# A change to a kernel

A Trainium2 kernel in raw Bass. Each change is traced through the code before it is run; then its result is given, and at the end why.

## The inputs

From the reference program:

~~~python
kernel_name = 'mk_recurrent_d2_jaxref_r8_8f3f67'
~~~

The reference program's inputs, by name, type and shape:

~~~text
L0_attn_w: float32 [4, 512, 128]
L0_attn_Wq: float32 [128, 128]
L0_attn_Wk: float32 [128, 128]
L0_attn_Wv: float32 [128, 128]
L0_attn_Wr: float32 [128, 128]
L0_attn_u_bias: float32 [16, 8]
L0_attn_v_bias: float32 [16, 8]
L0_ffn_w_gate: int32 [384, 128]
L0_ffn_w_up: int32 [384, 128]
L0_ffn_w_down: int32 [128, 384]
L1_attn_Wqkv: float32 [384, 128]
L1_attn_bqkv: float32 [384]
L1_attn_Wproj: float32 [128, 128]
L1_attn_bproj: float32 [128]
L1_ffn_Wr: float32 [128, 8]
L1_ffn_Wi: float32 [8, 128, 128]
L1_ffn_Wo: float32 [8, 128, 128]
~~~

## The kernel

This version passes the check below. Parts that the changes do not touch are left out, as marked.

~~~python
from contextlib import ExitStack
import numpy as np
import concourse.bass as bass
from concourse import mybir
from concourse.alu_op_type import AluOpType as ALU
ACT = mybir.ActivationFunctionType
AX = mybir.AxisListType
F32 = mybir.dt.float32
BF16 = mybir.dt.bfloat16
F16 = mybir.dt.float16
I32 = mybir.dt.int32
P = 128
NB, L, D = 4, 512, 128
H, DH = 16, 8
TPB = L // P
T = NB * TPB
HID = 384
E_CNT, TOPK = 8, 2
SCALE = 1.0 / float(np.sqrt(np.float32(DH)))
DEQ = 1.0 / 127.0
# ... lines 21 to 24 left out
SPLITS = 3
SLOTS = 2 * SPLITS - 1
VW = SPLITS * (DH + 1)
ROWS = SPLITS * SPLITS * DH
# ... lines 29 to 34 left out
MOE_DVE = 4
def tables():
# ... lines 37 to 42 left out
    turn = f * (key - (L - 1))
# ... lines 44 to 47 left out
    rot = np.stack([np.concatenate([cos_t[:, c:c + L // 2], sin_t[:, c:c + L // 2]], 1) for c in (0, L // 2)], 1)
# ... lines 49 to 69 left out
def build(nc, w, Wq, Wk, Wv, Wr, u_bias, v_bias, w_gate, w_up, w_down,
          Wqkv, bqkv, Wproj, bproj, Wr1, Wi, Wo, c_small, c_waves, c_rot, c_mask, out):
    ctx = ExitStack()
    with ctx:
# ... lines 74 to 84 left out
        xnT = sb("xnT", [P, NB * L + 1])
# ... lines 86 to 99 left out
        rot = sb("rot", [P, 2, L])
        mask = sb("mask", [P, TPB, WIDE])
        ub_col = sb("ub_col", [P, 1])
        vb_col = sb("vb_col", [P, 1])
        ub_row = sb("ub_row", [P, D])
        b_row = sb("b_row", [P, QKVR + D])
        arena = sb("arena", [P, 3 * NB * SPLITS * L // 2])
        parts = arena[:, :].bitcast(BF16).rearrange("p (a b s n) -> p a b s n", a=3, b=NB, s=SPLITS)
        qkv = arena[:, 0:T * QKVR].rearrange("p (t c) -> p t c", t=T)
        rest = sb("rest", [P, 2, L])
        v_parts = sb("v_parts", [P, T, H, VW], BF16)
# ... lines 111 to 120 left out
        o_all = sb("o_all", [P, T, H, DH + 1])
        qu_st = sb("qu_st", [ROWS, 2, L], BF16)
        qv_st = sb("qv_st", [ROWS, 2, L], BF16)
        k_st = sb("k_st", [ROWS, 2, L], BF16)
        wr_st = sb("wr_st", [ROWS, H, 2 * D], BF16)
        work = sb("work", [P, 7680])
        def area(at, *shape):
            n = int(np.prod(shape))
# ... lines 129 to 140 stand in the diff
        def B(i):
            return bank[i // 2][:, i % 2, :]
        in_x = [sem(f"in_x{i}") for i in range(2)]
        in_w0, in_wint, in_w1, in_small, in_tab, in_bias, in_b1 = (
            sem(n) for n in ("in_w0", "in_wint", "in_w1", "in_small", "in_tab", "in_bias", "in_b1"))
        block = ctx.enter_context(nc.Block())
        S = {}
# ... lines 148 to 150 left out
            return S[name]
        names = ["cast", "g_sum", "norm_in", "norm", "reach_in", "reach", "sigma", "v_split", "hi_done", "dve_self", "sd", "xn_ready", "turned_a", "evac_v", "evac_a", "proj", "part1", "part_done",
                 "scr", "wr_done", "init", "tok", "vt", "qk", "neg", "gu", "th", "hT", "down", "th2", "ffn_ready",
                 "g_done", "g_rot", "g_ready", "scored", "maxed", "shifted", "exped", "merged", "turned", "evaced",
# ... lines 155 to 161 stand in the diff
        ld = [sem(f"ld{i}") for i in range(2)]
        ldqv = [sem(f"ldqv{i}") for i in range(2)]
        ld_wr = sem("ld_wr")
        xr = w.rearrange("b (i p) c -> p (b i) c", p=P)
# ... lines 166 to 171 stand in the diff
            else:
                eng.wait_ge(S["evac_a"], act_fills.index(f) + 1)
        prod0 = area(0, T, D)
# ... lines 175 to 181 stand in the diff
        w16 = w_nat[:, WG:WG + 3, :].rearrange("p a c -> p (a c)").bitcast(F16)
        v_all = o_all[:, :, :, :].rearrange("p t h d -> p (t h d)")[:, 0:T * D].rearrange("p (t c) -> p t c", t=T)
        def group(a, i):
            return a[:, i::TPB]
        e1d = work[:, 0:H * T]
        e1 = work[:, 256:256 + H * T]
        den = area(512, T, H)
        num = area(768, TPB, NB, D)
        sc = area(2816, TPB, NB, NB * H)
        pr = area(3840, TPB, NB, NB * H)
        smax = area(4864, TPB, NB * H)
        ssum = area(5120, TPB, NB * H)
        gate = area(5376, TPB, NB, E_CNT)
        rank = area(5504, TPB, NB * E_CNT)
        rsum = area(5632, TPB, NB)
        lg = area(5648, TPB, NB, E_CNT)
        gt = area(5776, NB, E_CNT * E_CNT)
        eq = area(6032, NB, E_CNT * E_CNT)
        gated = area(6288, 2, (E_CNT - MOE_DVE) * D)
        offset = sb("offset", [P, T])
# ... lines 202 to 227 left out
        def _(sp):
            sp.dma_start(x[:, 0:8, :], xr[:, 0:8, :]).then_inc(in_x[0], 16)
            sp.dma_start(w_nat[:, WQ, :], Wq).then_inc(in_w0, 16)
            sp.dma_start(w_nat[:, WV, :], Wv).then_inc(in_w0, 16)
            sp.dma_start(w_nat[:, WK, :], Wk).then_inc(in_w0, 16)
            sp.dma_start(wr_nat[:, 0, :], Wr).then_inc(in_w0, 16)
            sp.dma_start(x[:, 8:16, :], xr[:, 8:16, :]).then_inc(in_x[1], 16)
            sp.dma_start(waves[:, :, :], c_waves).then_inc(in_tab, 16)
            sp.dma_start(rot[:, :, :], c_rot).then_inc(in_tab, 16)
            sp.dma_start(mask[:, :, :], c_mask).then_inc(in_tab, 16)
            sp.dma_start(w_nat[:, WI:WI + E_CNT, :], Wi.rearrange("e d h -> d e h")).then_inc(in_w1, 16)
            sp.dma_start(w_nat[:, WP, :], Wproj).then_inc(in_w1, 16)
            sp.dma_start(w_nat[:, WQKV:WQKV + 3, :], Wqkv.rearrange("(k p) c -> p k c", p=P)).then_inc(in_w1, 16)
            sp.dma_start(wT[:, WBLOCKS * D:], Wr1).then_inc(in_w1, 16)
            sp.dma_start(wo1[:, :, :], Wo.rearrange("e h d -> h e d")).then_inc(in_w1, 16)
            def piece(scr, h, b, lo, hi):
                at = scr[b, h:h + 1] if isinstance(h, int) else scr[b, bass.ds(h, 1)]
                return at[:, :, lo:hi].rearrange("a d s n -> (a d) s n")
            def load_qv(h, b, base):
                if base is not None:
                    sp.wait_ge(S["g_done"], base)
                for r in range(SPLITS):
                    rows = slice(r * SPLITS * DH, (r + 1) * SPLITS * DH)
                    sp.dma_start(qv_st[rows, b % 2, :], piece(qv_parts, h, b, 0, 3)).then_inc(ldqv[b % 2], 16)
            def load_quk(h, b, base):
                if base is not None:
                    sp.wait_ge(S["scored"], base)
                for r in range(SPLITS):
                    rows = slice(r * SPLITS * DH, (r + 1) * SPLITS * DH)
                    sp.dma_start(qu_st[rows, b % 2, :], piece(qu_parts, h, b, 0, 3)).then_inc(ld[b % 2], 16)
                    sp.dma_start(k_st[rows, b % 2, :], piece(k_parts, h, b, r, r + 3)).then_inc(ld[b % 2], 16)
            sp.wait_ge(S["wr_split"], 1)
            for s in range(SLOTS):
# ... lines 261 to 267 stand in the diff
                             parts[:, 2, b, 0:SPLITS - 1]).then_inc(S["scr"], 16)
            sp.wait_ge(S["wr_done"], 16 * SLOTS)
            for r in range(SPLITS):
                rows = slice(r * SPLITS * DH, (r + 1) * SPLITS * DH)
                sp.dma_start(wr_st[rows, :, :].rearrange("a h n -> a (h n)"),
                             wr_parts[:, r:r + 3].rearrange("d s h n -> d s (h n)")).then_inc(ld_wr, 16)
            sp.wait_ge(S["v_out"], T)
            sp.dma_start(v_next[0:P - 1, :, :], v_all[1:P, :, :]).then_inc(S["v_moved"], 16)
            sp.dma_start(v_next[P - 1:P, 0:T - 1, :], v_all[0:1, 1:T, :]).then_inc(S["v_moved"], 16)
            sp.dma_start(v_next[P - 1:P, T - 1, :], v_all[0:1, 0, :]).then_inc(S["v_moved"], 16)
            sp.wait_ge(S["scr"], 16 * NB * 4)
# ... lines 279 to 282 left out
            with sp.Fori(1, H) as h:
# ... lines 284 to 290 left out
            for i in range(TPB):
                sp.wait_ge(S["fin"], i + 1)
                sp.dma_start(group(outr, i), group(x, i)).then_inc(S["stored"], 16)
            sp.wait_ge(S["stored"], 16 * TPB)
        @block.gpsimd
        def _(pool):
            pool.memset(eps_col[:, :], EPS).then_inc(S["init"], 1)
            pool.memset(b_row[:, 3 * D:QKVR], 0.0).then_inc(S["init"], 1)
            pool.memset(xnT[:, NB * L:], 0.0).then_inc(S["init"], 1)
            pool.memset(ones[:, :], 1.0).then_inc(S["init"], 1)
            pool.memset(v_parts[:, :, :, DH:DH + 1], 1.0).then_inc(S["init"], 1)
            pool.memset(v_parts[:, :, :, 2 * DH + 1:2 * DH + 2], 0.0).then_inc(S["init"], 1)
            pool.memset(v_parts[:, :, :, 3 * DH + 2:], 0.0).then_inc(S["init"], 1)
# ... lines 304 to 306 left out
            def done(ins):
                order[0] += 1
                ins.then_inc(S["pool_order"], 1)
                pool.wait_ge(S["pool_order"], order[0])
            pool.wait_ge(in_w0, 64)
            pair = wr_nat[:, 0, :].rearrange("p (k two) -> p k two", two=2)
            swap = wr_nat[:, 1, :].rearrange("p (k two) -> p k two", two=2)
            pool.wait_ge(S["norm_in"], 2)
            pool.tensor_copy(swap[:, :, 0], pair[:, :, 1]).then_inc(S["swap"], 1)
            pool.tensor_copy(swap[:, :, 1], pair[:, :, 0]).then_inc(S["swap"], 1)
            pool.wait_ge(S["swap"], 2)
            both = wr_nat[:, :, :].rearrange("p a c -> p (a c)")
            done(pool.tensor_copy(wr_s[:, 0, :], both))
            done(pool.tensor_tensor(both, both, wr_s[:, 0, :], ALU.subtract))
            done(pool.tensor_copy(wr_s[:, 1, :], both))
            pool.tensor_tensor(wr_s[:, 2, :], both, wr_s[:, 1, :], ALU.subtract).then_inc(S["wr_split"], 1)
# ... lines 323 to 328 stand in the diff
            zero = ones_rows
            done(pool.memset(bias_rows, 0.0))
            done(pool.memset(zero, 0.0))
            for k in range(SPLITS):
                zeros = zero[:, 0:1].to_broadcast([P, BIASES])
                done(pool.tensor_tensor(bias_split[k], b_row[:, :], zeros, ALU.add))
                if k < SPLITS - 1:
                    done(pool.tensor_tensor(b_row[:, :], b_row[:, :], bias_split[k], ALU.subtract))
# ... lines 337 to 359 stand in the diff
                    pool.wait_ge(S["scored"], free)
                cols = slice(half * 256, half * 256 + 256)
                pool.tensor_tensor(g_sum[:, half, :], turned_g[:, half, 0:256], turned_g[:, half, 256:512],
                                   ALU.add).then_inc(S["g_sum"], 1)
                pool.tensor_tensor(g_sb[:, par, 0, cols], turned_g[:, half, 0:256], turned_g[:, half, 256:512],
                                   ALU.add).then_inc(S["g_sum"], 1)
                pool.wait_ge(S["g_sum"], 2 * n + 2)
                pool.tensor_tensor(g_sb[:, par, 1, cols], g_sum[:, half, :], g_sb[:, par, 0, cols],
                                   ALU.subtract).then_inc(S["g_ready"], 1)
            def merge(U, i):
                pool.wait_ge(S["exped"], U + 1)
                cols = slice(i * P, i * P + P)
                pool.tensor_tensor(prob[:, i, cols], prob[:, i, cols], prob[:, i, L:WIDE],
                                   ALU.add).then_inc(S["merged"], 1)
            def head(h, first, last):
                for b in range(NB):
                    for i in range(TPB):
                        ahead = {1: 1, 3: 2}.get(i)
                        if ahead and not (last and b + ahead >= NB):
# ... lines 379 to 385 stand in the diff
            rotate(2, 1, 0, None)
            head(0, True, False)
            with pool.Fori(1, H - 1) as h:
                head(h, False, False)
# ... lines 390 to 392 left out
            for i in range(TPB):
                if i == 2:
                    pool.wait_ge(S["den"], 1)
                    for j in (2, 3):
                        f = group(ffn, j).rearrange("p n (h d) -> p n h d", h=H)
                        pool.tensor_tensor(f, f, group(den, j).unsqueeze(3).to_broadcast([P, NB, H, DH]), ALU.mult)\
                            .then_inc(S["gate_over"], 1)
                pool.tensor_tensor(num[:, i].rearrange("p n (h d) -> p n h d", h=H),
                                   group(v_next, i).rearrange("p n (h d) -> p n h d", h=H),
                                   group(e1v, i).unsqueeze(3).to_broadcast([P, NB, H, DH]), ALU.mult).then_inc(S["next_share"], 1)
# ... lines 403 to 413 left out
            def expert_sums(i, tiles):
                for n in tiles:
                    k = NB * i + n
                    half = 2 * D
                    tmp = gated[:, k % 2, :]
                    pool.wait_ge(S["gated"], k + 1)
                    done(pool.tensor_tensor(tmp[:, 0:half], tmp[:, 0:half], tmp[:, half:2 * half], ALU.add))
                    pool.tensor_tensor(num[:, i, n, :], tmp[:, 0:D], tmp[:, D:2 * D], ALU.add).then_inc(S["moe_part"], 1)
                if tiles[-1] == NB - 1:
                    pool.wait_ge(S["moe_part"], NB * i + NB)
                    pool.wait_ge(S["moe_own"], NB * i + NB)
                    pool.tensor_tensor(group(moe, i), group(moe, i), num[:, i], ALU.add).then_inc(S["moes"], 1)
# ... lines 426 to 443 left out
        def _(act):
            act.dma_start(small[:, :], c_small).then_inc(in_small, 16)
            act.dma_start(vb_col[:, :], v_bias.rearrange("h (d o) -> (h d) o", o=1)).then_inc(in_bias, 16)
            act.dma_start(ub_col[:, :], u_bias.rearrange("h (d o) -> (h d) o", o=1)).then_inc(in_bias, 16)
# ... lines 448 to 453 left out
            act.activation(norms[:, :], norms[:, :], ACT.Sqrt).then_inc(S["norm"], 1)
            act.wait_ge(S["aggr"], T)
            act.activation(rstd[:, :], mean_var[:, :, 1], ACT.Sqrt, bias=eps_col[:, 0:1]).then_inc(S["sd"], 1)
            for f in act_fills:
# ... lines 458 to 468 stand in the diff
                src = B(2 * b + (kind == 2))
                if kind < 2:
                    act.activation(parts[:, kind, b, 0, :], src, ACT.Identity,
                                   bias=(vb_col, ub_col)[kind][:, 0:1]).then_inc(S["part1"], 1)
                else:
# ... lines 474 to 480 stand in the diff
                part1(n)
                part2(n - 1)
            part2(3 * NB - 1)
            for k in range(2):
                act.wait_ge(S["turned_w"], k + 1)
                act.activation(wT[:, (k + 1) * L:(k + 2) * L], B(k), ACT.Copy).then_inc(S["evac_w"], 1)
            act.wait_ge(S["evac_w"], 2)
            act.activation(w16, wT[:, WG * D:(WG + 6) * D], ACT.Copy).then_inc(S["w16"], 1)
# ... lines 489 to 495 stand in the diff
            def gate_tanh(j):
                act.wait_ge(S["gu"], j + 1)
                if j >= 3:
                    act.wait_ge(S["hT"], j - 2)
                act.activation(th[:, j % 3, :], B(2 * (j % 3)), ACT.Tanh, scale=DEQ / 2).then_inc(S["th"], 1)
            def out_tanh(b):
# ... lines 502 to 508 stand in the diff
                    out_tanh(j // 3 - 1)
            out_tanh(NB - 1)
            def high_half(U, u, first):
                act.wait_ge(S["turned"], U + 1)
                if not first:
                    act.wait_ge(S["pvd"], U - 3)
                act.activation(probT[:, u % 4, 0, :], B(4 + u % 2), ACT.Copy, scale=P_TOP).then_inc(S["hi_done"], 1)
            def head(h, first):
                for b in range(NB):
                    for i in range(TPB):
# ... lines 519 to 525 left out
                        bias = shift[:, h, u:u + 1] if isinstance(h, int) else shift[:, bass.ds(h, 1), u:u + 1]
                        act.activation(prob[:, i, :], s_sb[:, i, :], ACT.Exp, bias=bias,
                                       scale=scale_in[:, 0:1]).then_inc(S["exped"], 1)
# ... lines 529 to 536 left out
            act.activation(e1, e1d, ACT.Copy, scale=P_TOP).then_inc(S["e1"], 1)
            for n in range(2):
                act.wait_ge(S["wcd"], n + 1)
                act.activation(wc[:, 4 * n:4 * n + 4, :].rearrange("p e c -> p (e c)"), B(n), ACT.Copy).then_inc(S["wcb"], 1)
# ... lines 541 to 546 left out
            def normed(i):
                act.wait_ge(S["offset"], min(i, 2) + 1)
                for t in range(i, T, TPB):
                    act.activation(xn[:, t, :], x[:, t, :], ACT.Identity, scale=rstd[:, t:t + 1],
                                   bias=offset[:, t:t + 1]).then_inc(S["xn2"], 1)
            def xnT_out(i):
                act.wait_ge(S["turned_b"], i + 1)
                act.activation(group(xnT[:, 0:NB * L].rearrange("p (t c) -> p t c", c=P), i),
                               B(i % 2).rearrange("p (n c) -> p n c", c=P), ACT.Copy).then_inc(S["evac_b"], 1)
            def qkv_out(i):
                for n in range(NB):
                    k = NB * i + n
                    act.wait_ge(S["qkvd"], k + 1)
                    act.activation(qkv[:, TPB * n + i, :], B(2 + k % 2)[:, 0:QKVR], ACT.Copy).then_inc(S["qkvb"], 1)
# ... lines 561 to 563 left out
            def score_exp(i):
                act.wait_ge(S["pmax"], i + 1)
                act.activation(pr[:, i], sc[:, i], ACT.Exp, scale=SCALE).then_inc(S["pexp"], 1)
            def gate_experts(i, tiles):
                act.wait_ge(S["gate"], i + 1)
                for n in tiles:
                    k = NB * i + n
                    act.wait_ge(S["moed"], k + 1)
                    if k >= 2:
                        act.wait_ge(S["moe_part"], k - 1)
                    for e in range(MOE_DVE, E_CNT):
                        at = (e - MOE_DVE) * D
                        ins = act.activation(gated[:, k % 2, at:at + D], moe_bank(k)[:, 1, at:at + D], ACT.Copy,
                                             scale=gate[:, i, n, e:e + 1])
                    ins.then_inc(S["gated"], 1)
            def attnT_out(i):
                act.wait_ge(S["attnT"], i + 1)
                act.activation(attnT[:, i * L:(i + 1) * L], B(0), ACT.Copy).then_inc(S["attnTs"], 1)
            def moe_tanh(i):
                act.wait_ge(S["moes"], i + 1)
                act.activation(th_moe[:, i, :].rearrange("p (n c) -> p n c", n=NB), group(moe, i), ACT.Tanh,
                               scale=0.5).then_inc(S["gth"], 1)
# ... lines 586 to 621 left out
        def _(dve):
# ... lines 623 to 636 left out
            for t in range(T):
                dve.wait_ge(S["dve_self"], t + 1)
                dve.bn_aggr(mean_var[:, t, :], stats[:, t, :]).then_inc(S["aggr"], 1)
            dve.wait_ge(S["sd"], 1)
            link(dve.reciprocal(rstd[:, :], rstd[:, :]))
            for t in range(T):
                dve.tensor_scalar(xn[:, t, :], x[:, t, :], mean_var[:, t, 0:1], rstd[:, t:t + 1],
                                  ALU.subtract, ALU.mult).then_inc(S["xn_ready"], 1)
            dve.wait_ge(in_bias, 48)
            dve.wait_ge(S["norm"], 1)
            link(dve.scalar_tensor_tensor(out=reach[:, :], in0=vb_col[:, :], scalar=-1.0, in1=vb_col[:, :],
                                          op0=ALU.mult, op1=ALU.max))
            link(dve.scalar_tensor_tensor(out=reach[:, :], in0=norms[:, 0:1], scalar=float(np.sqrt(D)), in1=reach[:, :],
                                          op0=ALU.mult, op1=ALU.add))
            dve.tensor_tensor(reach[:, :], reach[:, :], norms[:, 1:2], ALU.mult).then_inc(S["reach_in"], 1)
            def fill_out(f):
                dve.wait_ge(S["turned_a"], f + 1)
                dve.tensor_copy(xnT[:, (f - 1) * L:f * L], B(f)).then_inc(S["evac_v"], 1)
            fill_out(dve_fills[0])
            dve.wait_ge(S["reach"], 1)
            link(dve.tensor_scalar(sigma[:, :], B(7)[:, 0:1], 4.0, 1.0 / G_TOP, ALU.max, ALU.mult))
            link(dve.tensor_scalar(scale_in[:, :], sigma[:, :], SCALE, None, ALU.mult))
            link(dve.tensor_scalar(scale_neg[:, :], sigma[:, :], -SCALE, None, ALU.mult))
            link(dve.reciprocal(sigma[:, :], sigma[:, :]))
            link(dve.tensor_scalar(ub_row[:, :], ub_row[:, :], sigma[:, 0:1], None, ALU.mult))
            link(dve.tensor_tensor(ub_col[:, :], ub_col[:, :], sigma[:, :], ALU.mult))
            link(dve.tensor_tensor(vb_col[:, :], vb_col[:, :], sigma[:, :], ALU.mult))
            dve.wait_ge(S["evac_a"], 1)
# ... lines 665 to 682 stand in the diff
                dve.tensor_copy(q_u[:, t % 2, :], bank_t[:, 0:D]).then_inc(S["q_u"], 1)
                dve.wait_ge(S["q_u"], t + 1)
                dve.tensor_tensor(prod0[:, t, :], bank_t[:, 2 * D:3 * D], q_u[:, t % 2, :], ALU.mult).then_inc(S["neg"], 1)
            dve.wait_ge(S["neg"], T)
            link(dve.tensor_reduce(s_next, prod0.rearrange("p t (h d) -> p (t h) d", d=DH), AX.X, ALU.add))
            dve.wait_ge(in_small, 16)
            link(dve.tensor_scalar(s_next, s_next, scale_neg[:, 0:1], None, ALU.mult))
# ... lines 690 to 695 stand in the diff
                dve.wait_ge(S["th"], j + 1)
                dve.scalar_tensor_tensor(out=hg[j % 3], in0=th[:, j % 3, :], scalar=1.0, in1=B(2 * (j % 3)),
                                         op0=ALU.add, op1=ALU.mult).then_inc(S["hg"], 1)
            def hidden_up(j):
                b = j // 3
                if b >= 2:
                    dve.wait_ge(S["down"], b - 1)
                dve.wait_ge(S["hg"], j + 1)
                dve.tensor_tensor(hidden[b % 2][:, j % 3, :], B(2 * (j % 3) + 1), hg[j % 3], ALU.mult).then_inc(S["hT"], 1)
# ... lines 705 to 726 stand in the diff
                src = B(7)[:, 0:4 * VW].rearrange("p (i s d) -> p i d s", i=4, s=SPLITS)
                if not isinstance(h, int):
                    dst = dst.rearrange("p i a d -> p i (a d)")
                dve.tensor_reduce(dst, src, AX.X, ALU.add).then_inc(S["o_evac"], 1)
            def low_half(U, u):
                dve.wait_ge(S["hi_done"], U + 1)
                dve.scalar_tensor_tensor(out=probT[:, u % 4, 1, :], in0=B(4 + u % 2), scalar=P_TOP, in1=probT[:, u % 4, 0, :],
                                         op0=ALU.mult, op1=ALU.subtract).then_inc(S["evaced"], 1)
            def head(h, first, last):
                for b in range(NB):
                    for i in range(TPB):
                        u = 4 * b + i
                        U = h * 16 + u
                        par = u % 2
                        if i in (0, 2) and not (last and b == NB - 1):
                            rotate(h * 8 + 2 * (b + 1) + i // 2, i // 2, False)
# ... lines 743 to 750 left out
                        dve.memset(pace[:, par:par + 1], 0.0)
                        dve.tensor_tensor_reduce(s_sb[:, i, :], bank[par][:, :, :].rearrange("p a c -> p (a c)")[:, 0:WIDE],
                                                 mask[:, i, :], 1.0, -3e38, ALU.add, ALU.max,
                                                 peak[:, par:par + 1]).then_inc(S["maxed"], 1)
# ... lines 755 to 757 left out
                        if isinstance(h, int):
                            dst, oth = shift[:, h, u:u + 1], neg_s[:, h, u:u + 1]
                        else:
                            dst = shift[:, bass.ds(h, 1), u:u + 1].rearrange("p a c -> p (a c)")
# ... lines 762 to 770 stand in the diff
            head(H - 1, False, True)
            for back in range(LOW_LAG, 0, -1):
                if back == TPB - 1:
                    o_evacuate(H - 1, NB - 2, H * 4 - 2)
# ... lines 775 to 782 left out
            link(dve.tensor_tensor(e1d, shift[:, :, :].rearrange("p h t -> p (h t)"),
                                   neg_s[:, :, :].rearrange("p h t -> p (h t)"), ALU.subtract))
# ... lines 785 to 787 left out
            link(dve.tensor_tensor(den, o_all[:, :, :, DH], e1.rearrange("p (h t) -> p t h", h=H), ALU.add))
            dve.reciprocal(den, den).then_inc(S["den"], 1)
            dve.wait_ge(S["den"], 1)
            def heads(a):
                return a.rearrange("p n (h d) -> p n h d", h=H)
            def result0(pair, between=None):
# ... lines 794 to 804 left out
                for i in pair:
                    if g:
                        dve.wait_ge(S["gate_over"], i - 1)
# ... lines 808 to 825 left out
            def norm_factors(g):
# ... lines 827 to 831 left out
                dve.scalar_tensor_tensor(out=o, in0=m, scalar=-1.0, in1=r, op0=ALU.mult, op1=ALU.mult).then_inc(S["offset"], 1)
            def router(i):
# ... lines 834 to 858 left out
                dve.scalar_tensor_tensor(out=gate[:, i].rearrange("p t e -> p (t e)"), in0=rank[:, i],
                                         scalar=TOPK - 0.5, in1=lg[:, i].rearrange("p t e -> p (t e)"),
                                         op0=ALU.is_lt, op1=ALU.mult).then_inc(S["gate"], 1)
            def over_batches(a):
                return a.rearrange("p n (m h) -> p n h m", m=NB)
            def score_sums(k, i):
# ... lines 865 to 873 left out
                dve.tensor_tensor(four, four, m.unsqueeze(2).to_broadcast([P, NB, NB, H]), ALU.subtract).then_inc(S["pmax"], 1)
            def probabilities(i):
# ... lines 876 to 880 left out
                dve.tensor_tensor(four, four, m.unsqueeze(2).to_broadcast([P, NB, NB, H]), ALU.mult).then_inc(S["probs"], 1)
            def value_sums(k, i):
# ... lines 883 to 887 left out
                dve.tensor_reduce(group(attn, i), products[k % 2].rearrange("p (n m c) -> p n c m", n=NB, m=NB),
                                  AX.X, ALU.add).then_inc(S["product_used"], 1)
            def experts(i, tiles):
                step = {}
                for e in range(MOE_DVE):
                    for n in tiles:
                        k = NB * i + n
                        m = moe[:, TPB * n + i, :]
                        src = moe_bank(k)[:, 0, e * D:(e + 1) * D]
# ... lines 897 to 899 left out
                        else:
                            after(step[n])
                            ins = dve.scalar_tensor_tensor(out=m, in0=src, scalar=gate[:, i, n, e:e + 1], in1=m,
# ... lines 903 to 905 left out
                        else:
                            ins.then_inc(S["moe_own"], 1)
            def result1(i):
# ... lines 909 to 915 left out
                dve.tensor_tensor(group(x, i), group(x, i), m, ALU.add).then_inc(S["fin"], 1)
# ... lines 917 to 950 left out
        def _(pe):
# ... lines 952 to 954 left out
            for f in range(FILLS):
                if f:
                    pe.wait_ge(S["xn_ready"], 4 * f)
                for j in range(4):
                    src = xn[:, 4 * (f - 1) + j, :] if f else w_nat[:, j, :]
# ... lines 960 to 979 left out
            for k in range(2):
                pe.wait_ge(S["rest"], 2 + k)
                turn_weights(k, B(k))
            for t in range(T):
                b8 = B(2 + t % 6)
                if t < 6:
                    pe.wait_ge(S["rest"], (5, 6, 8, 9, 11, 12)[t])
                else:
                    pe.wait_ge(S["v_out"], t - 5)
                pe.matmul(b8[:, 0:D], ones[0:1, :], ub_row[0:1, :], start=True, stop=False)
                pe.matmul(b8[:, 0:D], xnT[:, t * P:(t + 1) * P], wT[:, WQ * D:(WQ + 1) * D], start=False, stop=True)
                pe.matmul(b8[:, D:2 * D], xnT[:, t * P:(t + 1) * P], wT[:, WV * D:(WV + 1) * D], start=True, stop=True)
                pe.matmul(b8[:, 2 * D:3 * D], xnT[:, t * P + 1:(t + 1) * P + 1], wT[:, WK * D:(WK + 1) * D],
                          start=True, stop=True).then_inc(S["tok"], 1)
            pe.wait_ge(in_w1, 80)
            for k in range(2, 5):
                if k == 4:
                    pe.wait_ge(S["evac_w"], 3)
# ... lines 998 to 1003 stand in the diff
                    pe.wait_ge(S["hT"], j - 2)
                for which, blk in ((0, k), (1, 3 + k)):
                    for part in range(2):
                        ins = pe.matmul(B(2 * k + which), w16[:, blk * D:(blk + 1) * D], x16[:, part, b * L:(b + 1) * L],
                                        start=(part == 0), stop=(part == 1))
# ... lines 1009 to 1019 stand in the diff
            pe.wait_ge(S["x_low"], NB)
            pe.wait_ge(S["v_out"], T)
# ... lines 1022 to 1038 stand in the diff
                main, extra = bank[par][:, 0, :], bank[par][:, 1, 0:P]
                qu = qu_st[:, spar, i * P:(i + 1) * P]
                pe.matmul(main, qu, k_st[:, spar, :], start=True, stop=False)
                pe.matmul(extra, qu, k_st[:, spar, i * P:(i + 1) * P], start=True, stop=False)
                edge = (i + 1) * P
                for n, (pg, pw) in enumerate(((0, 0), (0, 1), (1, 0))):
                    g_low = g_sb[:, spar, pg, i * P:(i + 1) * P]
                    g_up = g_sb[:, spar, pg, i * P + 1:(i + 1) * P + 1]
                    done = n == 2
                    pe.matmul(main[:, 0:edge], g_low, waves[:, 0, pw, 0:edge], start=False, stop=(done and edge == L))
                    if edge < L:
                        pe.matmul(main[:, edge:L], g_up, waves[:, 1, pw, edge:L], start=False, stop=done)
                    ins = pe.matmul(extra, g_up, waves[:, 1, pw, i * P:edge], start=False, stop=done)
                ins.then_inc(S["scored"], 1)
            def transpose(U, par, i, first):
# ... lines 1054 to 1073 left out
            def head(h, first, last):
                for b in range(NB):
                    for i in range(TPB):
# ... lines 1077 to 1079 left out
                        if ahead and not (last and b + ahead >= NB):
                            nb, nh = ((b + ahead) % NB, h + (b + ahead) // NB)
                            if i == 3:
                                pe.wait_ge(ldqv[nb % 2], 48 * (2 * nh + nb // 2 + 1))
                            turn(h * 8 + 2 * (b + ahead) + (i == 1), nh, nb % 2, int(i == 1), False)
                        if i == 0:
                            pe.wait_ge(S["g_ready"], h * 8 + 2 * b + 2)
                            pe.wait_ge(ld[b % 2], 96 * (2 * h + b // 2 + 1))
                        scores(U, u % 2, b % 2, i, first and u < 2)
                        if not (first and u < T_LAG):
                            transpose(U - T_LAG, (u - T_LAG) % 2, (u - T_LAG) % 4, first and u < T_LAG + 2)
                        if u >= V_LAG:
                            values(U - V_LAG, h, u - V_LAG, h * 4 + (u - V_LAG) // 4, first and u < V_LAG + 4)
# ... lines 1093 to 1107 stand in the diff
            head(H - 1, False, True)
            U = H * 16
            for k in range(V_LAG):
                u = 16 + k - V_LAG
# ... lines 1112 to 1140 left out
            def every_expert(i, tiles):
                for n in tiles:
                    k = NB * i + n
                    t = TPB * n + i
                    if k >= 3:
                        pe.wait_ge(S["moe_own"], k - 2)
                        pe.wait_ge(S["gated"], k - 2)
# ... lines 1148 to 1219 left out
~~~

## The check

Each version is built for the chip and then run in the instruction-level simulator with its race detector on. The run must end, and the outputs must be finite and agree with the reference within bounds. A version can fail by a data race, a semaphore race, a deadlock, NaN or inf, wrong values, a read of memory that it has not written, or a refusal by the build. The simulator fills memory that was never written with NaN and refuses most reads of bytes that still belong to an earlier tile.

## Change 1, to the kernel above

~~~diff
--- before.py
+++ after.py
@@ -129,12 +129,12 @@
             names = "abcd"[:len(shape)]
             return work[:, at:at + n].rearrange(f"p ({' '.join(names)}) -> p {' '.join(names)}",
                                                 **dict(zip(names, shape)))
-        turned_g = area(0, 2, L)
-        g_sum = area(1024, 2, L // 2)
+        turned_g = arena[:, 0:2 * L].rearrange("p (a n) -> p a n", a=2)
+        g_sum = arena[:, 2 * L:3 * L].rearrange("p (a n) -> p a n", a=2)
         s_sb = area(1536, 4, WIDE)
         prob = arena[:, 6656:6656 + 4 * WIDE].rearrange("p (a n) -> p a n", a=4)
         probT = area(4096, 4, L).bitcast(F16).rearrange("p a (s n) -> p a s n", s=2)
-        g_sb = area(6144, 2, 2 * L // 2 + 2).bitcast(F16).rearrange("p a (s n) -> p a s n", s=2)
+        g_sb = arena[:, 3 * L:5 * L + 4].bitcast(F16).rearrange("p (a s n) -> p a s n", a=2, s=2)
         peak = sb("peak", [P, 2])
         pace = sb("pace", [P, 2])
         bank = [ctx.enter_context(nc.psum_tensor(f"bank{i}", [P, 2, 512], F32)) for i in range(4)]
@@ -155,7 +155,7 @@
                  "pvd", "o_evac", "e1_in", "e1", "x2_ready", "sd2", "xn2", "turned_b", "evac_b", "qkvd", "qkvb",
                  "wcd", "wcb", "moed", "moes", "lmax", "lexp", "pmax", "pexp", "attn", "attnT", "attnTs", "pj",
                  "res", "gth", "fin", "stored", "pool_order", "bias_rows", "next_share", "product_used", "product", "probs",
-                 "den", "gate_over", "gated", "moe_own", "moe_part", "offset", "gate", "swap", "wr_split", "part2", "part3", "rest", "x_high", "x_low", "v_out", "v_moved", "aggr",
+                 "den", "gate_over", "gated", "moe_own", "moe_part", "offset", "gate", "swap", "wr_split", "part2", "part3_p", "part3_v", "v_rest", "v_two", "rest", "x_high", "x_low", "v_out", "v_moved", "aggr",
                  "turned_w", "evac_w", "w16", "q_u", "hg"]
         for n in names:
             s_(n)
@@ -166,6 +166,8 @@
         outr = out.rearrange("b (i p) c -> p (b i) c", p=P)
         FILLS = 5
         dve_fills, act_fills = (1, 3), (0, 2, 4)
+        def after_part3(eng, n):
+            eng.wait_ge(S["part3_v" if n % 2 else "part3_p"], n // 2 + 1)
         def after_fill(eng, f):
             if f in dve_fills:
                 eng.wait_ge(S["evac_v"], dve_fills.index(f) + 1)
@@ -175,7 +177,8 @@
         s_next = work[:, 2304:2560]
         th = area(2560, 3, L)
         q_u = area(2048, 2, D)
-        hg = [area(4096, L), area(4096 + L, L), rest[:, 0, :]]
+        hg = [area(4096, L), area(4096 + L, L), area(1536, L)]
+        rests = [rest[:, 0, :], rest[:, 1, :], area(4096, L), area(4096 + L, L), area(2560, L)]
         hidden = [area(5120, 3, L), area(0, 3, L)]
         th2 = area(6656, 2, L)
         x16 = xn[:, :, :].rearrange("p t c -> p (t c)").bitcast(F16).rearrange("p (s n) -> p s n", s=2)
@@ -261,7 +264,7 @@
                 sp.dma_start(wr_parts[:, s].rearrange("d h n -> h d n"), wr_s[:, s % 3, :]).then_inc(S["wr_done"], 16)
             for b in range(NB):
                 for kind, scr in enumerate((qv_parts, qu_parts, k_parts)):
-                    sp.wait_ge(S["part3"], 3 * b + kind + 1)
+                    after_part3(sp, 3 * b + kind)
                     sp.dma_start(scr[b].rearrange("h d s n -> (h d) s n")[:, 0:SPLITS],
                                  parts[:, kind, b]).then_inc(S["scr"], 16)
                 sp.dma_start(k_parts[b].rearrange("h d s n -> (h d) s n")[:, SPLITS:],
@@ -323,6 +326,34 @@
             pool.wait_ge(in_wint, 48)
             for k in range(3):
                 pool.tensor_copy(w_nat[:, WG + 3 * k:WG + 3 * k + 3, :], w_int[:, 3 * k:3 * k + 3, :]).then_inc(S["cast"], 1)
+            for n in range(0, 3 * NB, 2):
+                pool.wait_ge(S["part2"], n + 1)
+                pool.tensor_tensor(parts[:, n % 3, n // 3, 2, :], rests[n % 5], parts[:, n % 3, n // 3, 1, :],
+                                   ALU.subtract).then_inc(S["part3_p"], 1)
+            def value_rest(b):
+                pool.wait_ge(S["v_out"], TPB * b + TPB)
+                if b >= 2:
+                    pool.wait_ge(S["v_split"], b - 1)
+                pool.tensor_tensor(rest[:, b % 2, :].rearrange("p (t h d) -> p t h d", t=TPB, h=H),
+                                   v_all[:, TPB * b:TPB * b + TPB, :].rearrange("p t (h d) -> p t h d", h=H),
+                                   v_parts[:, TPB * b:TPB * b + TPB, :, 0:DH], ALU.subtract).then_inc(S["v_rest"], 1)
+            def value_third(b):
+                pool.wait_ge(S["v_two"], b + 1)
+                ts = slice(TPB * b, TPB * b + TPB)
+                at = 2 * (DH + 1)
+                pool.tensor_tensor(v_parts[:, ts, :, at:at + DH],
+                                   rest[:, b % 2, :].rearrange("p (t h d) -> p t h d", t=TPB, h=H),
+                                   v_parts[:, ts, :, DH + 1:2 * DH + 1], ALU.subtract).then_inc(S["v_split"], 1)
+            pool.wait_ge(S["part3_v"], 3 * NB // 2)
+            pool.wait_ge(S["part3_p"], 3 * NB // 2)
+            for b in range(NB):
+                cols = slice(b * L, (b + 1) * L)
+                pool.wait_ge(S["x_high"], b + 1)
+                pool.tensor_tensor(x16[:, 1, cols], xnT[:, cols], x16[:, 0, cols], ALU.subtract).then_inc(S["x_low"], 1)
+                value_rest(b)
+                if b:
+                    value_third(b - 1)
+            value_third(NB - 1)
             pool.wait_ge(in_b1, 32)
             pool.wait_ge(S["init"], 7)
             pool.wait_ge(S["cast"], 3)
@@ -337,23 +368,6 @@
                 row = slice(32 * k, 32 * k + 1)
                 done(pool.tensor_tensor(bias_rows[row, :], bias_split[k][row, :], zeros[row, :], ALU.add))
             pool.memset(ones_rows, 1.0).then_inc(S["bias_rows"], 1)
-            for b in range(NB):
-                cols = slice(b * L, (b + 1) * L)
-                pool.wait_ge(S["x_high"], b + 1)
-                pool.tensor_tensor(x16[:, 1, cols], xnT[:, cols], x16[:, 0, cols], ALU.subtract).then_inc(S["x_low"], 1)
-            for n in range(3 * NB):
-                pool.wait_ge(S["part2"], n + 1)
-                pool.tensor_tensor(parts[:, n % 3, n // 3, 2, :], rest[:, n % 2, :], parts[:, n % 3, n // 3, 1, :],
-                                   ALU.subtract).then_inc(S["part3"], 1)
-            pool.wait_ge(S["v_moved"], 48)
-            for b in range(NB):
-                ts = slice(TPB * b, TPB * b + TPB)
-                vn = v_all[:, ts, :].rearrange("p t (h d) -> p t h d", h=H)
-                v1, v2, v3 = (v_parts[:, ts, :, (DH + 1) * k:(DH + 1) * k + DH] for k in range(3))
-                done(pool.tensor_copy(v1, vn))
-                done(pool.tensor_tensor(vn, vn, v1, ALU.subtract))
-                done(pool.tensor_copy(v2, vn))
-                pool.tensor_tensor(v3, vn, v2, ALU.subtract).then_inc(S["v_split"], 1)
             def rotate(n, par, half, free):
                 pool.wait_ge(S["g_rot"], n + 1)
                 if free is not None:
@@ -379,7 +393,7 @@
                             free = None if first and b + ahead < 2 else h * 16 + 4 * (b + ahead - 1)
                             rotate(h * 8 + 2 * (b + ahead) + (i == 1), (b + ahead) % 2, int(i == 1), free)
                         merge(h * 16 + 4 * b + i, i)
-            pool.wait_ge(S["ffn_ready"], NB)
+            pool.wait_ge(ldqv[0], 48)
             pool.memset(g_sb[:, :, :, L:], 0.0).then_inc(S["init"], 1)
             rotate(0, 0, 0, None)
             rotate(1, 0, 1, None)
@@ -458,11 +472,16 @@
                 act.wait_ge(S["turned_a"], f + 1)
                 dst = wT[:, 0:L] if f == 0 else xnT[:, (f - 1) * L:f * L]
                 act.activation(dst, B(f), ACT.Copy).then_inc(S["evac_a"], 1)
-            for b in range(NB):
+            def x_high(b):
                 cols = slice(b * L, (b + 1) * L)
                 after_fill(act, b + 1)
                 act.wait_ge(S["turned_a"], FILLS)
                 act.activation(x16[:, 0, cols], xnT[:, cols], ACT.Copy).then_inc(S["x_high"], 1)
+            def value_second(b):
+                act.wait_ge(S["v_rest"], b + 1)
+                act.activation(v_parts[:, TPB * b:TPB * b + TPB, :, DH + 1:2 * DH + 1],
+                               rest[:, b % 2, :].rearrange("p (t h d) -> p t h d", t=TPB, h=H), ACT.Copy)\
+                    .then_inc(S["v_two"], 1)
             def part1(n):
                 b, kind = n // 3, n % 3
                 act.wait_ge(S["proj"], 2 * b + (1 if kind < 2 else 2))
@@ -474,7 +493,7 @@
                     act.activation(parts[:, kind, b, 0, :], src, ACT.Copy).then_inc(S["part1"], 1)
             def part2(n):
                 act.wait_ge(S["rest"], n + 1)
-                act.activation(parts[:, n % 3, n // 3, 1, :], rest[:, n % 2, :], ACT.Copy).then_inc(S["part2"], 1)
+                act.activation(parts[:, n % 3, n // 3, 1, :], rests[n % 5], ACT.Copy).then_inc(S["part2"], 1)
             act.wait_ge(S["sigma"], 1)
             part1(0)
             for n in range(1, 3 * NB):
@@ -489,7 +508,14 @@
             for t in range(T):
                 act.wait_ge(S["tok"], t + 1)
                 act.wait_ge(S["neg"], t + 1)
-                act.activation(v_all[:, t, :], B(2 + t % 6)[:, D:2 * D], ACT.Copy).then_inc(S["v_out"], 1)
+                src = B(2 + t % 6)[:, D:2 * D]
+                act.activation(v_all[:, t, :], src, ACT.Copy)
+                act.activation(v_parts[:, t, :, 0:DH], src.rearrange("p (h d) -> p h d", h=H), ACT.Copy).then_inc(S["v_out"], 1)
+                if t % TPB == 1:
+                    x_high(t // TPB)
+                if t % TPB == 2 and t > TPB:
+                    value_second(t // TPB - 1)
+            value_second(NB - 1)
             for k in range(2, 5):
                 act.wait_ge(S["turned_w"], k + 1)
                 act.activation(wT[:, (k + 1) * L:(k + 2) * L], B(6 + k % 2), ACT.Copy).then_inc(S["evac_w"], 1)
@@ -502,7 +528,7 @@
                 act.wait_ge(S["down"], b + 1)
                 if b >= 2:
                     act.wait_ge(S["ffn_ready"], b - 1)
-                act.activation(th2[:, b % 2, :], B(6 + b % 2), ACT.Tanh, scale=DEQ ** 3 / 4).then_inc(S["th2"], 1)
+                act.activation(th2[:, b % 2, :], B(7), ACT.Tanh, scale=DEQ ** 3 / 4).then_inc(S["th2"], 1)
             for j in range(3 * NB):
                 gate_tanh(j)
                 if j >= 5 and j % 3 == 2:
@@ -665,18 +691,25 @@
             link(dve.tensor_scalar(wT[:, WQ * D:(WQ + 1) * D], wT[:, WQ * D:(WQ + 1) * D], sigma[:, 0:1], None, ALU.mult))
             dve.sem_inc(S["sigma"], 1)
             fill_out(dve_fills[1])
+            def part3(n):
+                dve.wait_ge(S["part2"], n + 1)
+                dve.tensor_tensor(parts[:, n % 3, n // 3, 2, :], rests[n % 5], parts[:, n % 3, n // 3, 1, :],
+                                  ALU.subtract).then_inc(S["part3_v"], 1)
             for n in range(3 * NB):
                 b, kind = n // 3, n % 3
                 dve.wait_ge(S["part1"], min(n + 2 if kind == 0 else n + 1, 3 * NB))
-                if n >= 2:
-                    dve.wait_ge(S["part3"], n - 1)
+                if n >= 5:
+                    after_part3(dve, n - 5)
                 src = B(2 * b + (kind == 2))
                 if kind < 2:
-                    ins = dve.scalar_tensor_tensor(out=rest[:, n % 2, :], in0=src, scalar=(vb_col, ub_col)[kind][:, 0:1],
+                    ins = dve.scalar_tensor_tensor(out=rests[n % 5], in0=src, scalar=(vb_col, ub_col)[kind][:, 0:1],
                                                    in1=parts[:, kind, b, 0, :], op0=ALU.add, op1=ALU.subtract)
                 else:
-                    ins = dve.tensor_tensor(rest[:, n % 2, :], src, parts[:, kind, b, 0, :], ALU.subtract)
+                    ins = dve.tensor_tensor(rests[n % 5], src, parts[:, kind, b, 0, :], ALU.subtract)
                 ins.then_inc(S["rest"], 1)
+                if n % 2 == 0 and n:
+                    part3(n - 1)
+            part3(3 * NB - 1)
             for t in range(T):
                 dve.wait_ge(S["tok"], t + 1)
                 bank_t = B(2 + t % 6)
@@ -690,6 +723,11 @@
             link(dve.tensor_tensor(neg_s[:, :, :].rearrange("p h t -> p t h"),
                                    s_next.rearrange("p (t h) -> p t h", h=H),
                                    last_key.unsqueeze(2).to_broadcast([P, T, H]), ALU.add))
+            def rotate(n, half, first):
+                dve.wait_ge(S["g_done"], n + 1)
+                if not first:
+                    dve.wait_ge(S["g_ready"], n - 1)
+                dve.tensor_tensor(turned_g[:, half, :], B(6), rot[:, half, :], ALU.mult).then_inc(S["g_rot"], 1)
             def hidden_gate(j):
                 if j >= 3:
                     dve.wait_ge(S["hT"], j - 2)
@@ -705,22 +743,25 @@
             def ffn_out(b):
                 dve.wait_ge(S["th2"], b + 1)
                 dve.scalar_tensor_tensor(out=ffn[:, 4 * b:4 * b + 4, :].rearrange("p t c -> p (t c)"), in0=th2[:, b % 2, :],
-                                         scalar=1.0, in1=B(6 + b % 2), op0=ALU.add, op1=ALU.mult).then_inc(S["ffn_ready"], 1)
-            dve.wait_ge(S["part3"], 3 * NB)
+                                         scalar=1.0, in1=B(7), op0=ALU.add, op1=ALU.mult).then_inc(S["ffn_ready"], 1)
+            dve.wait_ge(S["part3_p"], 3 * NB // 2)
+            dve.wait_ge(S["part3_v"], 3 * NB // 2)
             hidden_gate(0)
             for j in range(3 * NB):
                 if j + 1 < 3 * NB:
                     hidden_gate(j + 1)
                 hidden_up(j)
-                if j >= 5 and j % 3 == 2:
-                    ffn_out(j // 3 - 1)
+                if j >= 6 and j % 3 == 0:
+                    ffn_out(j // 3 - 2)
+                if j in (9, 10):
+                    if j == 9:
+                        dve.wait_ge(in_tab, 48)
+                        dve.wait_ge(ldqv[0], 48)
+                    rotate(j - 9, j - 9, True)
+            ffn_out(NB - 2)
             ffn_out(NB - 1)
+            dve.wait_ge(S["v_moved"], 48)
             dve.wait_ge(S["v_split"], NB)
-            def rotate(n, half, first):
-                dve.wait_ge(S["g_done"], n + 1)
-                if not first:
-                    dve.wait_ge(S["g_ready"], n - 1)
-                dve.tensor_tensor(turned_g[:, half, :], B(6), rot[:, half, :], ALU.mult).then_inc(S["g_rot"], 1)
             def o_evacuate(h, b, n):
                 dve.wait_ge(S["pvd"], 4 * n + 4)
                 dst = o_all[:, 4 * b:4 * b + 4, h, :] if isinstance(h, int) else o_all[:, 4 * b:4 * b + 4, bass.ds(h, 1), :]
@@ -762,9 +803,6 @@
                             oth = neg_s[:, bass.ds(h, 1), u:u + 1].rearrange("p a c -> p (a c)")
                         dve.scalar_tensor_tensor(out=dst, in0=peak[:, par:par + 1], scalar=scale_neg[:, 0:1], in1=oth,
                                                  op0=ALU.mult, op1=ALU.min).then_inc(S["shifted"], 1)
-            dve.wait_ge(in_tab, 48)
-            rotate(0, 0, True)
-            rotate(1, 1, True)
             head(0, True, False)
             with dve.Fori(1, H - 1) as h:
                 head(h, False, False)
@@ -998,6 +1036,14 @@
                 else:
                     pe.wait_ge(S["v_out"], 10 + k + 1)
                 turn_weights(k, B(6 + k % 2))
+            def turn(n, h, par, half, first):
+                if not first:
+                    pe.wait_ge(S["g_rot"], n)
+                cols = slice(half * 256, half * 256 + 256)
+                wr = wr_st[:, h, :] if isinstance(h, int) else wr_st[:, bass.ds(h, 1), :].rearrange("p a n -> p (a n)")
+                pe.matmul(B(6)[:, 0:256], wr[:, 0:D], qv_st[:, par, cols], start=True, stop=True)
+                pe.matmul(B(6)[:, 256:512], wr[:, D:2 * D], qv_st[:, par, cols], start=True, stop=True)\
+                    .then_inc(S["g_done"], 1)
             def gate_up(j):
                 b, k = j // 3, j % 3
                 if j >= 3:
@@ -1009,11 +1055,11 @@
                 ins.then_inc(S["gu"], 1)
             def down(b):
                 pe.wait_ge(S["hT"], 3 * b + 3)
-                if b >= 2:
-                    pe.wait_ge(S["ffn_ready"], b - 1)
+                if b >= 1:
+                    pe.wait_ge(S["ffn_ready"], b)
                 for i in range(TPB):
                     for k in range(3):
-                        ins = pe.matmul(B(6 + b % 2)[:, i * P:(i + 1) * P], hidden[b % 2][:, k, i * P:(i + 1) * P],
+                        ins = pe.matmul(B(7)[:, i * P:(i + 1) * P], hidden[b % 2][:, k, i * P:(i + 1) * P],
                                         wT[:, (WD + k) * D:(WD + k + 1) * D], start=(k == 0), stop=(k == 2))
                 ins.then_inc(S["down"], 1)
             pe.wait_ge(S["w16"], 1)
@@ -1022,17 +1068,17 @@
             pe.wait_ge(S["evac_w"], 5)
             for j in range(3 * NB):
                 gate_up(j)
-                if j >= 4 and j % 3 == 1:
+                if j >= 5 and j % 3 == 2:
                     down(j // 3 - 1)
+                if j >= 9:
+                    if j == 9:
+                        pe.wait_ge(in_tab, 48)
+                        pe.wait_ge(ld_wr, 48)
+                        pe.wait_ge(ldqv[0], 48)
+                    if j == 11:
+                        pe.wait_ge(ldqv[1], 48)
+                    turn(j - 9, 0, (j - 9) // 2, (j - 9) % 2, j == 9)
             down(NB - 1)
-            def turn(n, h, par, half, first):
-                if not first:
-                    pe.wait_ge(S["g_rot"], n)
-                cols = slice(half * 256, half * 256 + 256)
-                wr = wr_st[:, h, :] if isinstance(h, int) else wr_st[:, bass.ds(h, 1), :].rearrange("p a n -> p (a n)")
-                pe.matmul(B(6)[:, 0:256], wr[:, 0:D], qv_st[:, par, cols], start=True, stop=True)
-                pe.matmul(B(6)[:, 256:512], wr[:, D:2 * D], qv_st[:, par, cols], start=True, stop=True)\
-                    .then_inc(S["g_done"], 1)
             def scores(U, par, spar, i, first):
                 if not first:
                     pe.wait_ge(S["maxed"], U - 1)
@@ -1093,15 +1139,7 @@
                         elif not first:
                             values(U - V_LAG, h - 1, 16 - V_LAG + u, h * 4 - 1 - (V_LAG - 1 - u) // 4, False)
             pe.wait_ge(S["ffn_ready"], NB)
-            pe.wait_ge(in_tab, 48)
-            pe.wait_ge(ld_wr, 48)
-            pe.wait_ge(ldqv[0], 48)
             pe.wait_ge(S["init"], 8)
-            pe.wait_ge(S["v_split"], NB)
-            turn(0, 0, 0, 0, True)
-            turn(1, 0, 0, 1, False)
-            pe.wait_ge(ldqv[1], 48)
-            turn(2, 0, 1, 0, False)
             head(0, True, False)
             with pe.Fori(1, H - 1) as h:
                 head(h, False, False)
~~~

### Trace

1. The hunks in order.
 - `turned_g`, `g_sum` and `g_sb` move from `work` to `arena` words 0..1023, 1024..1535 and 1536..2563.
 - Semaphore `part3` splits into `part3_p`/`part3_v`; `v_rest` and `v_two` are added, with helper `after_part3`.
 - `hg[2]` moves to `area(1536, L)`, and five `rests` replace two.
 - SP waits through `after_part3`.
 - Pool gets even `part3`, `x_low`, `value_rest` and `value_third` ahead of the bias work, and waits `ldqv[0]` instead of `ffn_ready`.
 - ACT writes `v_parts` straight from PSUM, does `x_high` among the tokens, and runs `value_second`.
 - DVE does odd `part3`, rotates 0 and 1 inside the FFN loop, and later `ffn_out`.
 - PE puts `down` on B(7), turns 0..2 on B(6) inside the FFN loop, and drops the `v_split` wait.

2. Arena shapes. The arena has 3·4·3·512/2 = 9216 words. `g_sb` is 1028 words = 2056 fp16 = 2·2·514, so `[:, :, :, L:]` is two columns as before. `prob` occupies 6656..9215. The three new tensors are disjoint from each other and from `prob`, and no allocation grows.

3. Do the new arena tensors overwrite `parts` still being stored? Their bytes belong to kind 0. SP does `sp.wait_ge(S["scr"], 16 * NB * 4)` = 256, matching four DMAs for each of four batches. That wait stands before the omitted lines holding the first loads. DVE waits `ldqv[0]` ≥ 48 before rotate 0, and Pool waits the same before the `g_sb` memset. Three DMAs of 16 give 48, so every increment must land, as the Trainium skill's DMA page asks ("Why a DMA increments its semaphore by 16"). The loads of b=0 are issued after `scr` is complete, so the stores are finished. A later b=2 load can raise `ldqv[0]` only above a 48 already reached.

4. `rests` slots and cycles. DVE at n≥5 waits `after_part3(n-5)`: n=5 needs `part3_p`≥1, n=6 needs `part3_v`≥1 (part3(1), issued at n=2), n=11 needs `part3_p`≥4 (part3(6)). Each part3 waited `part2`, so both readers of the slot are finished. First trips: at n=2 DVE needs `part1`≥3, for which ACT has done part2(0) on `rest`≥1; then part3(1) needs `part2`≥2, which ACT does after part1(2). Middle: n=6 needs `part1`≥8, so ACT passes part2(5) on `rest`≥6, already given. Last: n=10 needs `part2`≥10, available since ACT does part1(10) then part2(9) on `rest`≥10. Part3(11) needs 12 rests, all issued. No cycle.

5. Work aliases of `rests`. Slots 2, 3, 4 are words 4096, 4608 and 2560. `prod0` is 0..2047, `q_u` 2048..2303 and `s_next` 2304..2559, so none overlaps. Slot 4 is later `th[0]`, written by ACT after `gu`; PE waits `x_low`=NB first, and Pool gives `x_low` only after `part3_v` and `part3_p` reach 6. `hg[0]` and `hg[1]` are written by DVE after its two part3 waits. `hg[2]` at 1536..2047 lies in `prod0`, whose reduce is linked on DVE before. `hidden[1]` ends at 1535.

6. Value split, by hand. Pool b=0: `x_high`≥1 (ACT t=1), `v_out`≥4, gives `v_rest`=1. Pool b=1: `x_high`≥2 (t=5), then `v_out`≥8. ACT at t=6 needs `v_rest`≥1, already given, so it reaches t=7; Pool then gives `v_rest`=2, and value_third(0) needs `v_two`≥1, given at t=6. Pool b=2 writes `rest[:, 0]` after `v_split`≥1. ACT t=10 needs `v_rest`≥2, t=14 needs 3, and value_second(3) needs 4; value_third(3) needs `v_two`≥4. All are met in order. `rest` was last used by slots 0 and 1, covered by Pool's two waits of 6.

7. Operands. Columns written are 0..7, 9..16 and 18..25 of 27; the memsets hold 8, 17 and 26. Pool sees only SBUF, and ACT reads PSUM fp32. The first ACT write of `v_all` has no increment, the second has. The skill's PSUM page states that ScalarE's queue is strict FIFO and engine-attached updates fire on completion, so `v_out` follows the first write too. DVE read the same bank earlier, and ACT waits `neg`, so those reads do not collide.

8. Is `v_parts` complete before PE `values`, and is `v_all` free before `o_all` is written? The former Pool subtract on `v_all` is gone, so the move DMAs need no guard from Pool. DVE waits `v_moved` 48 and `v_split` NB before `head`. The `maxed`, `shifted`, `exped` chain starts after that, and transposes need exps, so the first `values` follows. This also covers the v_parts memsets, with `init` 8.

9. `x_high` writes over `xn`. It waits `turned_a` = FILLS, so all transposes of `xn` are finished. Token matmuls only read `xnT`.

10. B(7) and B(6). `turn_weights` 2..4 use B(6), B(7), B(6); PE waits `evac_w` 5 before the FFN. `down(b)` waits `ffn_ready`≥b, given after DVE read B(7), and DVE's read followed ACT's through `th2`. Turns 1 and 2 wait `g_rot` 1 and 2. These are separate 2 KiB banks.

11. FFN loop cycle? PE j=5: down(0) needs `hT` 3, given. DVE j=6: gate(7), up(6) with `down`≥1, ffn_out(0). PE j=8: down(1) needs `ffn_ready` 1; DVE j=6 needs only `gu` 8 from gate_up(7), issued before. ACT j=8 waits `down` 2, then tanh(9). PE j=9 issues turn(0). DVE j=9 needs th 11, hence gate_up(10), which precedes turn(1) on PE; gate_up(10) needs `hT` 8, given. DVE then does ffn_out(1) and rotate(0), releasing turn(1). PE j=11: gate_up(11) needs `hT` 9; down(2) needs `ffn_ready` 2, given at DVE j=9; turn(2) needs `g_rot` 2 from DVE j=10, whose gate(11) needs gate_up(11), already issued. PE down(3) needs `ffn_ready` 3, from ffn_out(2) on `th2` 3 on `down` 3. ACT's last tanh waits `down` 4 and `ffn_ready` 2. All close. SP's first loads need scratch stores and `v_out`, not the FFN.

12. `rotate(2)` in DVE `head` waits `g_ready`≥1, so `turned_g` half 0 is free. Pool's rotate(0) comes after its memset. `qkv` later covers the arena bytes, but its ACT write waits `qkvd`, issued by PE past all scores.

13. Bias work now follows `x_low`, so it may overlap the FFN. Would `bias_split`, `bias_rows` or `w_int` share bytes with `work` or `ffn`? Their definitions are left out, as are other possible aliases of `rests` bytes before n=2. This stays open and no printed line shows a conflict.

14. Weighing: no fault follows from the printed lines. The riskiest new access is DVE's rotate 0 into `arena` at j=9, closed by `dve.wait_ge(ldqv[0], 48)` behind SP's `scr` wait of 256. The remaining doubt is the unseen placement of bias scratch. The forecast is that this version passes.

Verdict before the run: it passes the check (chance of passing: 77 in 100).

### Result

The version passed the check.

## Why change 1 passed

A near version failed with a data race:

~~~text
RaceCondition: Single-core race (core 0)
WRITE(arena) without proper synchronization with prior op READ(arena) which is Pool instruction #61, but this WRITE is only synchronized with Pool instructions through #56.
Prior Instruction I-404 :  PL TensorTensor out=[dt.float16@arena_set+4100:[[18432, 128], [1, 256]]] in=[dt.float32@arena_set:[[9216, 128], [1, 256]], dt.float32@arena_set+256:[[9216, 128], [1, 256]]] op=AluOpType.add  update:S[g_sum]++1
Current Instruction I-1858 : DVE TensorTensor wait:S[g_ready]>=1 out=[dt.float32@arena_set:[[9216, 128], [1, 512]]] in=[dt.float32@bank3_set:[[1024, 128], [1, 512]], dt.float32@rot_set:[[1024, 128], [1, 512]]] op=AluOpType.mult  update:S[g_rot]++1
~~~

From that version to this one:

~~~diff
--- before.py
+++ after.py
@@ -754,11 +754,12 @@
                 if j >= 6 and j % 3 == 0:
                     ffn_out(j // 3 - 2)
-                if j >= 9:
+                if j in (9, 10):
                     if j == 9:
                         dve.wait_ge(in_tab, 48)
                         dve.wait_ge(ldqv[0], 48)
-                    rotate(j - 9, (j - 9) % 2, j < 11)
+                    rotate(j - 9, j - 9, True)
             ffn_out(NB - 2)
             ffn_out(NB - 1)
+            dve.wait_ge(S["v_moved"], 48)
             dve.wait_ge(S["v_split"], NB)
             def o_evacuate(h, b, n):
~~~

The easiest place to break was the count of DVE rotates when they moved into the FFN loop. The passing version issues rotates 0 and 1 there, under `if j in (9, 10):`. DVE's `head(0, True, False)` then starts with `rotate(h * 8 + 2 * (b + 1) + i // 2, ...)`, which is rotate 2.

The near version used `if j >= 9:`, so j = 11 already issued rotate 2, and `head` issued it again. The repeat's waits, `g_done` ≥ 3 and `g_ready` ≥ 1, could already be met, so nothing held it behind Pool's read of the first copy. The message fits: I-404 reads `turned_g` half 0. It writes fp16 offset 4100 = 3072 + 1028, the `par` 1 row of `g_sb`, as in `rotate(2, 1, 0, None)`. I-1858 writes half 0 with `g_ready` ≥ 1, which covers Pool only through #56, not #61. That the two were the duplicate pair follows from the code. The deciding rule is from code and message: a wait already met by an earlier generation protects nothing later.

The same hunk adds `dve.wait_ge(S["v_moved"], 48)`. `v_all` aliases `o_all`, and Pool's former `v_moved` wait is gone, so this line orders the move DMAs before `o_evacuate`. The race reported is not this one; removing that wait alone was not run.

On a chip. No chip run of this version is shown, and a pass in the simulator leaves that open.

The trace in hindsight. The forecast was right. Step 8 closed the `v_moved` risk. Steps 11 and 12 placed rotates 0 and 1 in the loop and 2 in `head`, but never tested that each is issued once.

Step 9 is false in "Token matmuls only read `xnT`": they also read `wT`, `ones` and `ub_row`, though not `xn`. Step 11 is false in "DVE j=6 needs only `gu` 8": it also needs `th` 8, `hT` 5, `hg` 7, `down` 1 and `th2` 1, all obtainable.

Steps 3 and 14 rest on SP's left-out first loads, step 12 on the unseen `qkvd` increment, step 13 on unseen bias aliases. Step 7 infers completion order from a FIFO queue. The pass settles these doubts for the simulator only.

To carry over. When the first trips of a numbered producer are hoisted out of a loop, list every index issued before and inside the loop and check that each occurs exactly once, since a repeated index meets its old semaphore waits at once. When a wait is dropped from one engine, find who now holds the buffer's reuse behind it.
